# A change to a kernel

A Trainium2 kernel in raw Bass. Each change is traced through the code before it is run; then its result is given, and at the end why.

## The inputs

From the reference program:

~~~python
kernel_name = 'mk_flamingo_gated_d2_seqx_r4_2cb2d4'
~~~

The reference program's inputs, by name, type and shape:

~~~text
x: float32 [4, 512, 512]
ctx_512: float32 [4, 512, 128]
g_xattn: float32 [2]
g_ffn: float32 [2]
L0_xattn_W_k: float32 [128, 128]
L0_xattn_b_k: float32 [128]
L0_xattn_ln_gamma: float32 [512]
L0_xattn_ln_beta: float32 [512]
L0_ffn_w1: float32 [2048, 512]
L0_ffn_b1: float32 [2048]
L0_ffn_ln_g: float32 [2048]
L0_ffn_ln_b: float32 [2048]
L0_ffn_w2: float32 [512, 2048]
L0_ffn_b2: float32 [512]
L1_xattn_q_norm_w: float32 [512]
L1_xattn_k_norm_w: float32 [128]
L1_xattn_w_out: float32 [512, 512]
L1_ffn_gate_w: float32 [2816, 512]
L1_ffn_down_w: float32 [512, 1408]
L1_ffn_gate_norm_w: float32 [512]
L1_ffn_down_norm_w: float32 [1408]
~~~

## The kernel

This version passes the check below. Parts that the changes do not touch are left out, as marked.

~~~python
import concourse.bass as bass
from concourse import mybir
from contextlib import ExitStack
P = 128
BATCH, SEQ, DIM = 4, 512, 512
TILES = SEQ // P
CH = DIM // P
CTX = 128
INNER = 2048
IC = INNER // P
INTER = 1408
NC1 = INTER // P
# ... lines 13 to 23 left out
class Tally:
# ... lines 25 to 31 left out
    def value(self):
        at = self.base + self.k
        return at if self.turn is None else self.turn * self.per + at
# ... lines 35 to 394 left out
def ffn0(nc, a, ph, sb, ps, sem, g):
# ... lines 396 to 399 left out
    HALF = INNER // 2
# ... lines 401 to 440 left out
    with nc.Block() as block:
# ... lines 442 to 454 left out
        def _(dve):
# ... lines 456 to 469 left out
            def quantised(p):
# ... lines 471 to 473 left out
                at = n % 4
# ... lines 475 to 489 left out
                small.mark(nc.vector.tensor_scalar(xq[:, at:at + 2, 0:DIM], xc[:], -MAGIC, None, ALU.add))
# ... lines 491 to 494 left out
                term = xq[:, at:at + 2, DIM:].rearrange("p t (w j) -> p t w j", j=HD)
# ... lines 496 to 701 left out
        def _(pe):
# ... lines 703 to 705 left out
                pe.wait_ge(xq_ready, n + 1)
                if n >= 1:
                    pe.wait_ge(xqT_ready, n)
                for c in range(CH + 1):
                    last = nc.tensor.transpose(t1_ps[:, c * P:(c + 1) * P], xq[:, n % 4, c * P:(c + 1) * P], ident_b[:])
                last.then_inc(xqt_done, 1)
            def up(n, k):
                if not valid(n):
                    return
                if k == 0:
                    pe.wait_ge(xqT_ready, n + 1)
                if n >= 1:
                    pe.wait_ge(silu_done, 2 * n + k - 1)
                for m in range(2):
                    at = k * HALF + m * DIM
                    for c in range(CH):
                        nc.tensor.matmul(up_ps[k][:, m * DIM:(m + 1) * DIM], xqT[:, n % 4, c, :],
                                         w1q[:, c, at:at + DIM], start=(c == 0), stop=False)
                    last = nc.tensor.matmul(up_ps[k][:, m * DIM:(m + 1) * DIM], xqT[:, n % 4, CH, :],
                                            b1x[:, at:at + DIM], start=False, stop=True)
                last.then_inc(up_done, 1)
            def turn_hidden(n, k):
                if not valid(n):
                    return
                if k == 0:
                    pe.wait_ge(q2_ready, n + 1)
                if n >= 1:
                    pe.wait_ge((first_turned, second_turned)[k], n)
                for c in range(IC // 2):
                    at = k * HALF + c * P
                    last = nc.tensor.transpose(t2_ps[k][:, c * P:(c + 1) * P], q2[:, n % 2, at:at + P], ident_b[:])
                last.then_inc(q2t_done, 1)
            def down(n, k):
                if not valid(n):
                    return
                if k == 0 and n >= 1:
                    pe.wait_ge(y_read, n)
                pe.wait_ge((first_turned, second_turned)[k], n + 1)
                for c in range(k * IC // 2, (k + 1) * IC // 2):
                    last = nc.tensor.matmul(y_ps[:], q2T[:, n % 2, c, :], w2q[:, c, :], start=(c == 0), stop=(c == IC - 1))
                if k == 1:
                    last.then_inc(y_done, 1)
            pe.wait_ge(g["b1x_loaded"], 16 * 9)
            turn_inputs(0)
            turn_inputs(1)
            up(0, 0)
            up(0, 1)
            for p in range(PAIRS + 1):
                n = 2 * p
                up(n + 1, 0)
                turn_hidden(n - 2, 0)
                turn_hidden(n - 2, 1)
                up(n + 1, 1)
                down(n - 2, 0)
                turn_hidden(n - 1, 0)
                down(n - 2, 1)
                turn_inputs(n + 2)
                turn_inputs(n + 3)
                up(n + 2, 0)
                up(n + 2, 1)
                turn_hidden(n - 1, 1)
                down(n - 1, 0)
                down(n - 1, 1)
def xattn1(nc, a, ph, sb, ps, sem, g):
    EPS = 1e-5
    xs, ident, ident_b, ident_h, ones, gate4, minus_half = (
        g["xs"], g["ident"], g["ident_b"], g["ident_h"], g["ones"], g["gate4"], g["minus_half"])
    gateq, downq, w1_scale = g["gateq"], g["downq"], g["w1_scale"]
    cos, ssin, qw, kw, maskf, kctx, const_loaded = (
        g["cos"], g["ssin"], g["qw"], g["kw"], g["maskf"], g["kctx"], g["const_loaded"])
    AUG, FULL = 3 * HD, 3 * HD + 2
    ONE_PAIR = (1.0 + 15.0 / 8192.0) / 128.0
    QUERY_UNITS = [(0, 0, 4), (1, 0, 2), (1, 2, 2)] + [(i, n, 1) for i in (2, 3) for n in range(GROUP)]
    KEY_UNITS = [(k, n, 1) for k in (0, 1) for n in range(GROUP)] + [(2, 0, 2), (2, 2, 2), (3, 0, 4)]
    PER = len(QUERY_UNITS)
    GROUPS = BATCH * KV_HEADS
    UNITS = GROUPS * PER
    SPAN = KV_HEADS * PER
    ROWS_AT = (PER + 1, PER + 2)
    LAG = PER + 4
    WIDTH = [SEQ - k * P for k in range(TILES)]
    START = [GROUP * sum(WIDTH[:k]) for k in range(TILES)]
    CELLS = GROUP * sum(WIDTH)
    WEIGHED, TOTALLED, EXPANDED, ATTENDED, PROJECTED = LAG + 11, LAG + 16, LAG + 18, LAG + 19, LAG + 22
    PIECES = [("gate", k // 2, k % 2, INTER) for k in range(2 * CH)] + [("down", c, min(c + 3, NC1), (min(c + 3, NC1) - c) * DIM)
                                                                    for c in range(0, NC1, 3)]
    NP, GATES, ROOM, STAGES = len(PIECES), 2 * CH, 3 * DIM, 2
    TURNED = 2
    SUM_AT, SUM_EVERY, QUANT_AT, QUANT_EVERY = 4, 6, 86, 7
    def t(name, shape, dt=fp32):
        return sb("c_" + name, shape, dt, ph)
    def s(name):
        return sem("c_" + name, ph)
    values = [g["vctx"], t("values1", [P, TILES, CTX])]
    woT = t("woT", [P, CH, DIM])
    mask = t("mask", [P, P], bf16)
    pattern = t("pattern", [P, TILES, HD])
    chosen = t("chosen", [P, TILES, P])
    bn, mv, vq, cq = t("bn", [P, TILES, 6]), t("mv", [P, TILES, 2]), t("vq", [P, TILES]), t("cq", [P, TILES])
    ksq, kss, vk, ck = t("ksq", [P, TILES, CTX]), t("kss", [P, TILES]), t("vk", [P, TILES]), t("ck", [P, TILES])
    xk, xw, turned, xsin = t("xk", [P, TILES, CTX]), t("xw", [P, DIM]), t("turned", [P, TURNED, DIM]), t("xsin", [P, DIM])
    ksin = xsin[:].rearrange("p (t d) -> p t d", t=TILES)
    kaug = t("kaug", [P, TILES, KV_HEADS, AUG], fp16)
    qaug = t("qaug", [P, TILES, HEADS, AUG], fp16)
    kT = t("kT", [P, 2, KV_HEADS, SEQ], fp16)
    qaT = t("qaT", [P, HEADS, SEQ], fp16)
    nmax = t("nmax", [P, 2, TILES, GROUP])
    nparts = t("nparts", [P, 2, TILES, GROUP, 2], fp16)
    probs = t("probs", [P, 2, CELLS])
    psum = t("psum", [P, GROUP, WIDTH[1]])
    rden = t("rden", [P, P])
    attnT = t("attnT", [P, CH, SEQ])
    stage = t("stage", [P, STAGES, ROOM])
    wabs, wtot, winv = t("wabs", [P, NP]), t("wtot", [P, 2]), t("winv", [P, 2])
    s_ps = [ps(f"c_s{k}", [P, SEQ], where=ph) for k in range(2)]
    e_ps = [ps(f"c_e{k}", [P, SEQ], where=ph) for k in range(3)]
    av_ps, y_ps = ps("c_av", [P, SEQ], where=ph), ps("c_y", [P, SEQ], where=ph)
    tr_ps = ps("c_tr", [P, 2 * SEQ], fp16, ph)
    row_ps = [bank[:].bitcast(fp16) for bank in e_ps]
    den_ps = tr_ps[:].bitcast(fp32)
    out_ps = [y_ps[:], den_ps, y_ps[:], den_ps]
    wo_loaded, kctx_loaded, values_loaded = s("wo_loaded"), s("kctx_loaded"), s("values_loaded")
    setup, psetup, step, pstep = s("setup"), s("pool_setup"), s("dve_step"), s("pool_step")
    vq_ready, cq_ready, vk_ready, ck_ready = s("vq_ready"), s("cq_ready"), s("vk_ready"), s("ck_ready")
    xk_ready, k_ready, khi_ready, khi2_ready, klo_ready = (
        s("xk_ready"), s("k_ready"), s("khi_ready"), s("khi2_ready"), s("klo_ready"))
    xw_ready, qcos_ready, xsin_ready, q_ready, qhi_ready, qlo_ready = (
        s("xw_ready"), s("qcos_ready"), s("xsin_ready"), s("q_ready"), s("qhi_ready"), s("qlo_ready"))
    tr_done, tr_read = s("tr_done"), s("tr_read")
    s_done, max_ready, nparts_ready = s("s_done"), s("max_ready"), s("nparts_ready")
    e_done, e_read, psum_ready = s("e_done"), s("e_read"), s("psum_ready")
    av_done, av_read, den_done, rden_ready, expanded, attn_ready = (
        s("av_done"), s("av_read"), s("den_done"), s("rden_ready"), s("expanded"), s("attn_ready"))
    y_done, y_read = s("y_done"), s("y_read")
    w_loaded = [s(f"w_loaded{k}") for k in range(STAGES)]
    wabs_ready, wtot_ready, wtot_done, w_scale_ready, winv_ready = (
        s("wabs_ready"), s("wtot_ready"), s("wtot_done"), s("w_scale_ready"), s("winv_ready"))
    scaled_ready, clipped, w_ready = s("w_scaled"), s("w_clipped"), s("w_ready")
    def halves(ap, heads):
        return ap.rearrange("p (h s j) -> p h s j", h=heads, s=2)
    def region(slot, k):
        return probs[:, slot, START[k]:START[k] + GROUP * WIDTH[k]].rearrange("p (n q) -> p n q", n=GROUP)
    def group(u):
        return u // PER, u % PER
    def stage_of(m):
        return stage[:, m % STAGES, 0:PIECES[m % NP][3]]
    def target(k):
        kind, c, h, n = PIECES[k]
        if kind == "gate":
# ... lines 855 to 861 stand in the diff
                   key=lambda f: f[0])
    TURN_AT = [f[0] for f in FILLS]
    TURNS = [f[1:] for f in FILLS]
    END = UNITS + LAG + PER + 20
    EXP_FILL, ROWS_FILL = {}, {}
    for u in range(END):
        if 0 <= u - LAG < UNITS:
            EXP_FILL[u - LAG] = len(EXP_FILL) + len(ROWS_FILL)
        for k in range(2):
            if u >= ROWS_AT[k] and (u - ROWS_AT[k]) % PER == 0 and (u - ROWS_AT[k]) // PER < GROUPS:
                ROWS_FILL[(u - ROWS_AT[k]) // PER, k] = len(EXP_FILL) + len(ROWS_FILL)
    def exp_of(G, r):
        return EXP_FILL[G * PER + r] + 1
    def TURNED_FOR(G):
        b, grp = G // KV_HEADS, G % KV_HEADS
        return 1 + max(k for k, f in enumerate(TURNS) if f[0] == b and f[1] in (("keys", grp // 2), ("heads", 2 * grp + 1)))
    def TURNS_BEFORE(b):
        return 1 + max(k for k, f in enumerate(TURNS) if f[0] == b - 1)
    def KEYS_BEFORE(b):
        return 1 + max(k for k, f in enumerate(TURNS) if f[0] == b - 1 and f[1][0] == "keys")
    with nc.Block() as block:
        @block.sync
        def _(sp):
            view = a["ctx"].rearrange("b (t p) d -> p b t d", p=P)
            gate = a["gateT"].rearrange("(c p) n -> p c n", p=P)
            down = a["downT"].rearrange("(c p) n -> p c n", p=P)
            def load_piece(m):
                kind, c, h, n = PIECES[m % NP]
                if STAGES <= m < NP + STAGES:
                    sp.wait_ge(wabs_ready, m - STAGES + 1)
                elif m >= NP + STAGES:
                    sp.wait_ge(w_ready, m - STAGES - NP + 1)
                if kind == "gate":
                    sp.dma_start(stage_of(m), gate[:, c, h * INTER:(h + 1) * INTER]).then_inc(w_loaded[m % STAGES], 16)
                else:
                    sp.dma_start(stage_of(m).rearrange("p (c n) -> p c n", n=DIM), down[:, c:h, :]).then_inc(w_loaded[m % STAGES], 16)
            def load_keys(b):
                sp.wait_ge(xk_ready, b)
                sp.dma_start(kctx[:], view[:, b]).then_inc(kctx_loaded, 16)
            def load_values(b):
                if b >= 2:
                    sp.wait_ge(av_done, (b - 1) * KV_HEADS)
                sp.dma_start(values[b % 2][:], view[:, b]).then_inc(values_loaded, 16)
            sp.dma_start(woT[:], a["w_outT"].rearrange("(c p) n -> p c n", p=P)).then_inc(wo_loaded, 16)
            load_values(1)
            load_keys(1)
            for m in range(4):
                load_piece(m)
            load_keys(2)
            for m in range(4, NP - 1):
                load_piece(m)
            load_keys(3)
            load_piece(NP - 1)
            load_piece(NP)
            load_values(2)
            for m in range(NP + 1, NP + 6):
                load_piece(m)
            load_values(3)
            for m in range(NP + 6, 2 * NP):
                load_piece(m)
            sp.dma_start(g["gw"][:], a["gate_w"].rearrange("(o n) -> o n", o=1).broadcast_to([P, DIM])).then_inc(g["vec1_loaded"], 16)
        KEYS, KEYS_SCALED, KEYS_TURNED, KEYS_SPLIT = 2, 5, 8, 18
        STATS = 9
        TURN, EACH, SPLIT = 14, 3, 6
        def at_batch(u, offset):
            b = (u - offset) // SPAN
            return b if (u - offset) % SPAN == 0 else None
        @block.gpsimd
        def _(pool):
            chain = Tally(pstep)
            def keys_scale(b):
                pool.wait_ge(vk_ready, b + 1)
                nc.gpsimd.tensor_tensor(ck[:], vk[:], minus_half[:], ALU.pow).then_inc(ck_ready, 1)
            def queries_scale(b):
                pool.wait_ge(vq_ready, b + 1)
                nc.gpsimd.tensor_tensor(cq[:], vq[:], minus_half[:], ALU.pow).then_inc(cq_ready, 1)
            def turn_keys(b, i):
                if i == 0:
                    pool.wait_ge(xk_ready, b + 1)
                    if b:
                        pool.wait_ge(q_ready, b * TILES)
                table = cos[:, i, :].rearrange("p (o j) -> p o j", o=1).broadcast_to([P, KV_HEADS, HD])
                chain.mark(nc.gpsimd.tensor_tensor(ksq[:, i, :].rearrange("p (h j) -> p h j", j=HD),
                                                   xk[:, i, :].rearrange("p (h j) -> p h j", j=HD), table, ALU.mult))
                for k in range(2):
                    chain.mark(nc.gpsimd.tensor_tensor(
# ... lines 948 to 1001 left out
            for u in range(END):
# ... lines 1003 to 1005 left out
                G, r = group(u - LAG)
# ... lines 1007 to 1009 left out
        def _(dve):
# ... lines 1011 to 1144 left out
            for u in range(END):
# ... lines 1146 to 1149 left out
                G, r = group(u - TOTALLED - 1)
                if r == 0 and 0 <= G < GROUPS:
                    inverse_sums(G)
                G, r = group(u - EXPANDED - 1)
                if r == 0 and 0 <= G < GROUPS:
                    attended(G)
                for i in range(TILES):
                    H, r = group(u - PROJECTED - i - 1)
# ... lines 1158 to 1170 left out
        def _(act):
# ... lines 1172 to 1186 left out
            def turned_out(k, b, what):
                act.wait_ge(tr_done, k + 1)
                kind, at = what
                if kind == "keys":
                    nc.scalar.activation(kT[0:AUG, b % 2, 2 * at:2 * at + 2, :],
                                         tr_ps[0:AUG, :].rearrange("p (h n) -> p h n", h=2), ACT.Copy).then_inc(tr_read, 1)
                else:
                    nc.scalar.activation(qaT[0:AUG, 2 * at:2 * at + 2, :],
# ... lines 1195 to 1201 left out
            def exponentials(u):
# ... lines 1203 to 1210 left out
                at = START[k] + n * WIDTH[k]
                nc.scalar.activation(probs[:, G % 2, at:at + width], e_ps[fill % 3][:, 0:width], ACT.Exp).then_inc(e_read, 1)
# ... lines 1213 to 1234 left out
            for k in range(2, EARLY):
                turned_out(k, *TURNS[k])
            for u in range(END):
                if 0 <= u - LAG < UNITS:
                    exponentials(u - LAG)
# ... lines 1240 to 1243 left out
                G, r = group(u - WEIGHED - TILES)
                if r == 0 and 0 <= G < GROUPS:
                    weighed_out(G)
                for k in range(EARLY, len(TURNS)):
                    if TURN_AT[k] == u:
# ... lines 1249 to 1265 left out
        def _(pe):
# ... lines 1267 to 1271 left out
            def turn(k):
                b, (kind, at) = TURNS[k]
                take("tr", tr_read, k + 1)
                if kind == "keys":
                    pe.wait_ge(klo_ready, b + 1)
                    pe.wait_ge(khi2_ready, b + 1)
                    blocks = [kaug[:, i, h, :] for h in (2 * at, 2 * at + 1) for i in range(TILES)]
                else:
                    pe.wait_ge(qlo_ready, (b + 1) * TILES)
                    blocks = [qaug[:, i, h, :] for h in (2 * at, 2 * at + 1) for i in range(TILES)]
# ... lines 1282 to 1300 left out
            def rows(G, k):
# ... lines 1302 to 1306 left out
                for m in range(2):
                    for i in range(TILES):
                        at = m * SEQ + i * P
                        last = nc.tensor.transpose(row_ps[fill % 3][AUG:FULL, at:at + P], nparts[:, G % 2, i, 2 * k + m, :], ident_h[:])
# ... lines 1311 to 1365 left out
            for k in range(EARLY):
# ... lines 1367 to 1370 left out
            for u in range(END):
                if u < UNITS:
                    scores(u)
                if 0 <= u - LAG < UNITS:
                    shifted(u - LAG)
# ... lines 1376 to 1379 left out
                for k in range(EARLY, len(TURNS)):
                    if TURN_AT[k] == u:
                        turn(k)
                for k in range(TILES):
                    G, r = group(u - WEIGHED - k)
                    if r == 0 and 0 <= G < GROUPS:
                        weigh(G, k)
                G, r = group(u - TOTALLED)
                if r == 0 and 0 <= G < GROUPS:
                    total(G)
                G, r = group(u - EXPANDED)
                if r == 0 and 0 <= G < GROUPS:
                    expand(G)
                for i in range(TILES):
                    G, r = group(u - PROJECTED - i)
# ... lines 1395 to 1400 left out
def ffn1(nc, a, ph, sb, ps, sem, g):
# ... lines 1402 to 1405 left out
    PART = INTER // PARTS
# ... lines 1407 to 1444 left out
    with nc.Block() as block:
# ... lines 1446 to 1647 left out
        def _(pe):
# ... lines 1649 to 1657 left out
            def up(n, i, parts):
# ... lines 1659 to 1662 left out
                for k in parts:
# ... lines 1664 to 1666 left out
                    for half in range(2):
                        at = half * INTER + k * PART
                        for c in range(CH):
                            last = nc.tensor.matmul(gu_ps[k % 2][:, half, 0:PART], xqT[:, i % 2, c, :],
                                                    gateq[:, c, at:at + PART], start=(c == 0), stop=(c == CH - 1))
# ... lines 1672 to 1746 left out
~~~

## The check

Each version is built for the chip and then run in the instruction-level simulator with its race detector on. The run must end, and the outputs must be finite and agree with the reference within bounds. A version can fail by a data race, a semaphore race, a deadlock, NaN or inf, wrong values, a read of memory that it has not written, or a refusal by the build. The simulator fills memory that was never written with NaN and refuses most reads of bytes that still belong to an earlier tile.

## Change 1, to the kernel above

~~~diff
--- before.py
+++ after.py
@@ -855,7 +855,7 @@
             return gateq[:, c, h * INTER:(h + 1) * INTER]
         return downq[:, c:h, :].rearrange("p c n -> p (c n)")
     EARLY = 4
-    KEYS_OUT, HEADS_OUT = (29, 33), (35, 37, 45, 47, 56, 58, 60, 62)
+    KEYS_OUT, HEADS_OUT = (23, 25), (33, 36, 39, 45, 51, 56, 59, 62)
     SUM_END = 82
     FILLS = sorted([(SPAN * (b - 1) + at, b, ("keys", k)) for b in range(BATCH) for k, at in enumerate(KEYS_OUT)]
                    + [(SPAN * (b - 1) + at, b, ("heads", k)) for b in range(BATCH) for k, at in enumerate(HEADS_OUT)],
~~~

### Trace

1. The single hunk changes `KEYS_OUT` from (29, 33) to (23, 25) and `HEADS_OUT` from (35, 37, 45, 47, 56, 58, 60, 62) to (33, 36, 39, 45, 51, 56, 59, 62). Both feed `FILLS`, hence `TURN_AT`, `TURNS`, `TURNED_FOR`, `TURNS_BEFORE` and `KEYS_BEFORE`. The objects touched include `tr_ps`, `kaug`, `qaug`, `kT`, `qaT`, `tr_done` and `tr_read`. `EARLY = 4` stays, and no shape or allocation changes.

2. Constants. `KEY_UNITS` contains (2, 0, 2), (2, 2, 2), (3, 0, 4), so GROUP = 4. `QUERY_UNITS` has 3 + 8 = 11 entries, so PER = 11. There are two key turns of two heads each, so KV_HEADS = 4, which agrees with CTX = 128 and HD = 32. Eight head turns of two heads give HEADS = 16. Then SPAN = 44, GROUPS = 16, UNITS = 176, LAG = 15 and END = 176 + 15 + 11 + 20 = 222.

3. Batch 0 positions are `SPAN * (b - 1) + at` = at - 44.
   Old: keys -15, -11; heads -9, -7, 1, 3, 12, 14, 16, 18.
   New: keys -21, -19; heads -11, -8, -5, 1, 7, 12, 15, 18.
   Batch 1 starts at 23 in the new list, so sorting does not mix it into batch 0. Indices 0 to 9 are batch 0 in the order just given.

4. Who issues each turn? PE has a prologue `for k in range(EARLY):`, whose body is left out, and then, inside `for u in range(END)`, `for k in range(EARLY, len(TURNS)): if TURN_AT[k] == u: turn(k)`. In the old list exactly four positions are negative (indices 0 to 3), and index 4 stands at 1. In the new list five are negative: -21, -19, -11, -8, -5. Index 4, `("heads", 2)` of batch 0, has `TURN_AT[4] = -5`. The loop variable u starts at 0, so the equality never holds, and the prologue range stops at 3. `turn(4)` is never issued.

5. Does ACT skip the same one? It uses `for k in range(2, EARLY): turned_out(k, *TURNS[k])` and the same `TURN_AT[k] == u` test, so `turned_out(4)` is skipped too. `qaT` heads 4 and 5 of batch 0 get no write. Whether this shows up as a stale read or as a stop depends on the counts.

6. Counts. After the prologue, PE has issued turns 0 to 3, giving `tr_done` = 4. ACT copies them out with `.then_inc(tr_read, 1)`, giving `tr_read` = 4. The next turn at u = 1 is index 5, `("heads", 3)`. Its `take("tr", tr_read, k + 1)` passes 6; the body of `take` is left out. If it records the count the bank's next user must see, turn 5 itself waits for 4 and passes, and `tr_done` becomes 5.

7. ACT reaches `turned_out(5)` at its u = 1 and executes `act.wait_ge(tr_done, k + 1)`, which is `tr_done >= 6`. The value is 5. Only another PE turn can raise it, and that is index 6 at u = 7.

8. Can PE reach and pass turn 6? It must take the `tr` bank again, whose last recorded release is `tr_read >= 6`. `tr_read` stands at 4, because ACT is stopped before copy 5. PE therefore waits on ACT and ACT waits on PE. If `take` instead waited for its own predecessor count, turn 5 would need `tr_read >= 5` against 4, and would stop even earlier.

9. Could another reader run first and fail differently? Group 1 uses heads 4 to 7. `TURNED_FOR(1)` searches for `("keys", 0)` and `("heads", 3)`; the largest index is 5, so it returns 6. The wait that uses it is in a left-out line of the score code; as a count on `tr_read` it would hold the missing heads' readers at u = 11. Group 0 needs `("heads", 1)`, index 3, count 4, which is met, so its scores read written bytes.

10. The other batches: b = 1 has 23, 25, 33, 36, 39, 45, 51, 56, 59, 62, all nonnegative, and later batches add 44 each. The maximum is 88 + 62 = 150, below END. Keys 1 at 23 versus readiness of `klo_ready` is guarded by `pe.wait_ge(klo_ready, b + 1)`, so an early turn delays PE. The producer schedule behind it is partly unseen, and nothing is claimed from it.

11. Ranking: the dropped index 4 is certain on every schedule, and it puts the positional waits one ahead of the real number of increments. The first consequence is ACT waiting for `tr_done >= 6` at 5 while PE needs ACT's `tr_read`. Missing `qaT` data lies behind that stop. The forecast is a deadlock early in `xattn1`.

Verdict before the run: it deadlocks (chance of passing: 2 in 100).

### Result

The version deadlocked.

~~~text
DeadlockException: Deadlock detected!
simulate(): machine quiescent with 40 timeline(s) still parked — deadlock:
  core 0 I-3036: parked on SemWait { wait: SyncWait { sync_type: semaphore, id: 216, ant_name: Some("c_wabs_ready"), wait_mode: sem_ge_imm, wait_value: Some(1), wait_reg: None }, receive_overhead_ns: 0 }
  core 0 I-3155: parked on SemWait { wait: SyncWait { sync_type: semaphore, id: 183, ant_name: Some("c_vq_ready"), wait_mode: sem_ge_imm, wait_value: Some(2), wait_reg: None }, receive_overhead_ns: 35 }
  core 0 I-3541: parked on SemWait { wait: SyncWait { sync_type: semaphore, id: 200, ant_name: Some("c_s_done"), wait_mode: sem_ge_imm, wait_value: Some(9), wait_reg: None }, receive_overhead_ns: 7 }
[cut]
~~~

## Trying a fix

Step 4 found it: `EARLY = 4` skips turn 4 at -5. `c_s_done` >= 9 likely fits a stop at step 8's turn 6, u = 7, after eight score units; `c_wabs_ready` >= 1 and `c_vq_ready` >= 2 likely follow. The message is cut. A repair must issue five early turns.

~~~diff
--- before.py
+++ after.py
@@ -855,5 +855,5 @@
             return gateq[:, c, h * INTER:(h + 1) * INTER]
         return downq[:, c:h, :].rearrange("p c n -> p (c n)")
-    EARLY = 4
+    EARLY = 5
     KEYS_OUT, HEADS_OUT = (23, 25), (33, 36, 39, 45, 51, 56, 59, 62)
     SUM_END = 82
~~~

With `EARLY = 5`, PE issues turns 0 to 4 before the loop and ACT copies them out, so `tr_done` and `tr_read` match the indices again. The next turn stands at 1. Later head turns come after the last shifted unit of the heads they replace: 39 after 36, 51 after 47, 59 after 58. The remaining risks are a left-out use of `EARLY` and key turns at 23 ahead of a hidden producer. Chance of passing: 85 in 100.

The patched version passed the check.

The run confirms that index 4 in the prologue ends the deadlock; the patched version was not run on a chip. It cures the fault, adds no wait but those that turn 4 itself carries, and keeps both new tables. It does not show how `take` counts. "A repair must issue five early turns" is too strong: moving the entry at 39 to 44, for example, would also leave four negative positions, at the cost of part of the change; that was not run. The literal 5 still needs a recount whenever the tables move.

## Why change 1 failed

The deciding rule comes from the code: the waits count turns by index, so every index has to be issued once, in the prologue or at its `TURN_AT`. In the original kernel exactly four positions were negative, matching the constant. A chip would hang too (not run), since the Trainium skill's page "Debugging Trainium Hangs" lists unsatisfiable semaphore waits as a cause of hangs.

The trace in hindsight. The forecast was right. Step 4 decided it, and steps 7 and 8 followed the counts. Steps 6 and 8 rested on the left-out body of `take`, and step 9 on a left-out wait in the score code. Step 6 rested also on the left-out body of PE's prologue and on the copies of turns 0 and 1, since the printed ACT loop starts at 2; the count for `EARLY = 5` before the patched run rests on the same lines. The parked `c_s_done` value favours the first reading of `take`: turn 5 passes at u = 1 and PE stops at u = 7. The other reading would have stopped it at u = 1, after two score units. Missing `qaT` data, the second consequence in step 11, has the same cause, and the patched version lacks it because index 4 is issued in the prologue.

To carry over. When a schedule table is retuned and a fixed prologue length covers the entries that fall before the loop's first trip, recount the negative positions against that constant. One entry issued nowhere leaves every later wait that counts by index one increment short.
